# A change to a kernel

A Trainium2 kernel in raw Bass. Each change is traced through the code before it is run; then its result is given, and at the end why.

## The inputs

From the reference program:

~~~python
kernel_name = 'mk_decoder_preln_d1_seqx_r8_65db7a'
~~~

The reference program's inputs, by name, type and shape:

~~~text
x: float32 [16, 64, 512]
ctx_4096: float32 [16, 64, 512]
L0_attn_w_q: float32 [512, 4096]
L0_attn_w_k: float32 [512, 1024]
L0_attn_w_v: float32 [512, 1024]
L0_attn_w_o: float32 [4096, 512]
L0_attn_w_lq: float32 [512, 128]
L0_attn_w_lk: float32 [128, 4096]
L0_attn_w_lv: float32 [512, 4096]
L0_attn_w_lo: float32 [4096, 512]
L0_xattn_Wq: float32 [512, 64]
L0_xattn_Wk: float32 [512, 64]
L0_xattn_Wv: float32 [512, 64]
L0_xattn_Wo: float32 [64, 512]
L0_xattn_bo: float32 [64]
L0_xattn_g: float32 [1, 64, 1]
L0_ffn_w_gate: float32 [1376, 512]
L0_ffn_w_up: float32 [1376, 512]
L0_ffn_w_down: float32 [512, 1376]
L0_ffn_ri_in: int32 [512]
L0_ffn_ri_mid: int32 [1376]
~~~

## The kernel

This version passes the check below. Parts that the changes do not touch are left out, as marked.

~~~python
from contextlib import ExitStack
import numpy as np
import concourse.bass as bass
from concourse import mybir
P = 128
BATCH, SEQ, DM = 16, 64, 512
TOK = BATCH * SEQ
NT = TOK // P
KT = DM // P
HEADS, KVH, HD = 32, 8, 128
GROUP = HEADS // KVH
HB = 2 * GROUP
ITERS = HEADS // HB
SCALE = 1.0 / float(np.sqrt(HD))
WS = 64.0
# ... lines 16 to 25 left out
AX = mybir.AxisListType
# ... lines 27 to 52 left out
        self.engine, self.sem, self.base, self.n = engine, sem, 0, 0
    def link(self, instruction):
        self.mark(instruction)
        self.wait()
# ... lines 57 to 71 left out
def layernorm_stats(dve, chain, nc, X, st, mv, rs, loaded=None):
# ... lines 73 to 105 left out
def attention_phase(nc, X, const, const_in, x_loaded, x_in, w_q, w_k, w_v, w_o, w_lq, w_lk, w_lv, w_lo,
                    idx_in, idx_mid, ri_in_cols, ri_mid_cols, ri_mid_last, wT_blocks, wdT_blocks, scratch, scratch_d,
                    u_stored, sem):
    with ExitStack() as ctx:
        def sb(name, shape, dt=F32):
            return ctx.enter_context(nc.sbuf_tensor(name, shape, dt))
        def ps(name, shape, dt=F32):
            return ctx.enter_context(nc.psum_tensor(name, shape, dt))
# ... lines 114 to 147 left out
        xn = s_sb[:, :, :].rearrange("p a b -> p (a b)").rearrange("p (a b) -> p a b", a=2)
# ... lines 149 to 170 left out
        S = ps("S", [P, 2 * NT, SEQ])
# ... lines 172 to 185 left out
        var_ready, root_ready, xn_ready = sem("var_ready"), sem("root_ready"), sem("xn_ready")
# ... lines 187 to 215 left out
        def _(sp):
# ... lines 217 to 226 left out
            for t in range(NT):
                sp.dma_start(X[:, t, :], x_in[t * P:(t + 1) * P, :]).then_inc(x_loaded[t], 16)
# ... lines 229 to 252 left out
        def _(pool):
# ... lines 254 to 281 left out
            for p, d in enumerate(PAIRS):
# ... lines 283 to 292 left out
                nc.gpsimd.tensor_tensor(unit16[0:d.n, :, 1, 0:d.w], unit_w[0:d.n, :, 0:d.w], unit16[0:d.n, :, 0, 0:d.w],
                                        ALU.subtract).then_inc(u_lo, 1)
# ... lines 295 to 298 left out
        def _(act):
# ... lines 300 to 305 left out
            def unit_round(p):
# ... lines 307 to 309 left out
                nc.scalar.activation(w, w, ACT.Copy, scale=WS, bias=ROUND).then_inc(u_round, 1)
# ... lines 311 to 322 left out
            act.sem_inc(pj_free, 2)
            act.sem_inc(t_free, 2)
# ... lines 325 to 334 left out
            for c in range(2):
                act.wait_ge(lq_psum, c + 1)
                hi_of(LQ[:, 0, c * HALF:(c + 1) * HALF], OB[c][:, :], 1 / WS).then_inc(lq_hi, 1)
# ... lines 338 to 418 left out
        def _(dve):
# ... lines 420 to 436 left out
            for j in range(NT // 2):
                if j >= 1:
                    dve.wait_ge(xt_psum, 2 * j)
                for t in (2 * j, 2 * j + 1):
                    nc.vector.tensor_scalar(xn[:, t % 2, :], X[:, t, :], mv[:, t, 0:1], rs[:, t:t + 1],
                                            ALU.subtract, ALU.mult).then_inc(xn_ready, 1)
# ... lines 443 to 445 left out
                if j == 2:
                    dve.wait_ge(wlq_hi, 1)
                    lo_of(wlq[:, 1], wlq_raw[:, :], wlq[:, 0], WS).then_inc(wlq_lo, 1)
# ... lines 449 to 451 left out
            lo_of(kv16[:, 1], kv_raw[:, :], kv16[:, 0], WS).then_inc(kv_lo, 1)
            for c in range(2):
                dve.wait_ge(lq_hi, c + 1)
                lo_of(LQ[:, 1, c * HALF:(c + 1) * HALF], OB[c][:, :],
                      LQ[:, 0, c * HALF:(c + 1) * HALF], 1 / WS).then_inc(lq_lo, 1)
            for par in range(2):
                dve.wait_ge(wt_hi, par + 1)
                lo_of(w16[:, par, 1], w_raw[:, par], w16[:, par, 0], WS).then_inc(wt_lo, 1)
            def value_lo(values, step, c):
                r = slice(4 * c, 4 * c + 4)
                lo_of(values[:, 1, r, :], PJ[step % 2][:, :].rearrange("p (t d) -> p t d", d=HD),
                      values[:, 0, r, :], 1 / WS).then_inc(value_low, 1)
# ... lines 464 to 480 left out
            def x_add(tile, index):
                dve.wait_ge(out_full, index + 1)
                t = token_tile(tile)
                nc.vector.scalar_tensor_tensor(X[:, t, :], OB[tile % 2][:, :], 1 / WS, X[:, t, :],
                                               ALU.mult, ALU.add).then_inc(x_added, 1)
            def o_low(group):
                for part in range(2):
                    c = slice(part * GROUP, (part + 1) * GROUP)
                    dve.wait_ge(o_hi, 2 * group + part + 1)
                    lo_of(o16[:, 1, c], o_raw[:, part], o16[:, 0, c], WS).then_inc(o_lo, 1)
            def unit_scales(p):
                d = PAIRS[p]
                dve.wait_ge(u_full, p + 1)
                for u in d.parts:
                    ins = nc.vector.tensor_reduce(d.per_block(u_rec, u), d.columns(TBW, u), AX.X, ALU.max,
# ... lines 496 to 500 left out
                nb = slice(0, d.w // QB16)
                nc.vector.tensor_scalar(u_scale[0:d.n, :, nb], u_rec[0:d.n, :, nb], WS / 7.0, WS * TINY,
                                        ALU.mult, ALU.max).then_inc(u_scaled, 1)
                dve.wait_ge(u_scaled, p + 1)
                nc.vector.reciprocal(u_rec[0:d.n, :, nb], u_scale[0:d.n, :, nb]).then_inc(rec_ready, 1)
            def body(it, first, last):
                own.enter(PRO, it, D_BODY)
                for h in range(HB):
                    n = it * HB + h
                    g, a = divmod(h, 4)
                    more = not (last and h == HB - 1)
# ... lines 512 to 518 left out
                    if a == 2 and not (last and g == 1):
                        dve.wait_ge(kv_hi, it * 2 + g + 2)
                        lo_of(kv16[:, 1], kv_raw[:, :], kv16[:, 0], WS).then_inc(kv_lo, 1)
# ... lines 522 to 535 left out
                    own.link(nc.vector.tensor_reduce(rmax[:, :], s_sb[:, :, :], AX.X, ALU.max))
                    nc.vector.tensor_tensor(s_sb[:, :, :], s_sb[:, :, :],
                                            rmax[:, :].unsqueeze(2).to_broadcast([P, 2 * NT, SEQ]),
                                            ALU.subtract).then_inc(shifted, 1)
                    dve.wait_ge(exp_done, n + 1)
                    own.link(nc.vector.tensor_reduce(rsum[:, :], s_sb[:, :, :], AX.X, ALU.add))
                    own.link(nc.vector.reciprocal(rsum[:, :], rsum[:, :]))
                    nc.vector.tensor_tensor(s_sb[:, :, :], s_sb[:, :, :],
                                            rsum[:, :].unsqueeze(2).to_broadcast([P, 2 * NT, SEQ]),
                                            ALU.mult).then_inc(p_ready, 1)
                    if out:
                        x_add(2 * a, out_before(it, h))
                    if not (last and h >= HB - 2):
                        dve.wait_ge(wt_hi, n + 3)
                        lo_of(w16[:, h % 2, 1], w_raw[:, h % 2], w16[:, h % 2, 0], WS).then_inc(wt_lo, 1)
# ... lines 551 to 573 left out
                if last:
# ... lines 575 to 584 left out
        def _(pe):
            PASSES = ((0, 0), (0, 1), (1, 0))
            def project(out, pairs, done=None):
                n, last = 0, None
                for lhs, rhs in pairs:
                    for a, b in PASSES:
                        last = nc.tensor.matmul(out, lhs(a), rhs(b), start=(n == 0), stop=(n == 3 * len(pairs) - 1))
                        n += 1
                return last
# ... lines 594 to 600 left out
            for j in range(NT // 2):
                for b in range(2):
# ... lines 603 to 605 left out
                    for r in range(2):
                        pe.wait_ge(xn_ready, 2 * j + r + 1)
                        for c in (2 * b, 2 * b + 1):
                            ins = nc.tensor.transpose(cols[:, c - 2 * b, :, r, :],
                                                      xn[:, r, c * P:(c + 1) * P], ident)
# ... lines 611 to 668 left out
            def body(it, first, last):
                for h in range(HB):
# ... lines 671 to 673 left out
                    more = not (last and h == HB - 1)
# ... lines 675 to 720 left out
                    for kind in range(2):
                        pe.wait_ge(p_low, 2 * n + kind + 1)
                        for u in range(NT):
                            j, s = divmod(u, 2)
                            vals = v[:, g % 2] if kind == 0 else lv[:, par]
                            for i, (b, c) in enumerate(PASSES):
                                for r in range(2):
                                    rows = slice(64 * r, 64 * r + 64)
# ... lines 729 to 744 left out
def cross_phase(nc, X, const, const_in, gather_rows, ctx_loaded, ctx_in, ctxT_in, WqT, WkT, Wv, WoT, bo, gain, sem):
    with ExitStack() as stack:
        def sb(name, shape, dt=F32):
            return stack.enter_context(nc.sbuf_tensor(name, shape, dt))
        def ps(name, shape, dt=F32):
            return stack.enter_context(nc.psum_tensor(name, shape, dt))
        CH = SEQ
        XH, XD = 8, 64
        HID = XH * XD
        JT = HID // P
        NN = DM // P
# ... lines 756 to 762 left out
        xn = sb("x_xn", [P, DM])
        ctx_raw = sb("x_ctx", [P, NT, DM])
        XS = sb("x_XS", [P, BATCH, DM], F16)
        CS = sb("x_CS", [P, BATCH, DM], F16)
        w_raw = sb("x_wraw", [P, 2, HID])
        w16 = sb("x_w16", [P, 2, 2, HID], F16)
        wv_sb = sb("x_wv", [64, XH, CH])
        wo_sb = sb("x_wo", [64, XH, CH])
        U = sb("x_U_sb", [P, HID])
# ... lines 772 to 774 left out
        ct = sb("x_ct", [P, 2, NN, CH])
        kmax = sb("x_kmax", [P, 2, JT])
        knmax = sb("x_knmax", [P, 2, JT])
        ksum = sb("x_ksum", [P, 2, JT])
        krec = sb("x_krec", [P, JT])
        ek = sb("x_ek", [P, 2, JT, DM])
        eT = sb("x_eT", [P, NN, HID])
        qmax = sb("x_qmax", [P, NN, XH])
        qsum = sb("x_qsum", [P, 2, NN, XH])
        qs = sb("x_qs", [P, 2, NN, HID])
        qT = sb("x_qT", [P, 2, JT, DM])
        GT = sb("x_GT", [P, HID])
        MT = sb("x_MT", [P, 2, JT, CH])
        y = sb("x_y", [P, NT, DM])
# ... lines 789 to 796 stand in the diff
        names = ("wqk_loaded wvo_loaded small_loaded own var_ready root_ready xn_ready xs_hi xs_lo cs_hi cs_lo "
                 "wqk_hi wqk_lo u_full u_ready k_full k_free kneg_ready q_full q_free q_exp "
                 "qrec_ready q_normed t_full t_free g_full gt_ready m_full mt_ready y_full y_free sq_ready "
                 "ss_full rec_ready bc_full bc_free ssroot_ready const2").split()
        s = {n: sem("x_" + n) for n in names}
        ct_loaded = [sem("x_ct_loaded0"), sem("x_ct_loaded1")]
        block = stack.enter_context(nc.Block())
        @block.sync
        def _(sp):
# ... lines 806 to 809 left out
            for t in range(NT):
                sp.dma_start(ctx_raw[:, t, :], ctx_in[t * P:(t + 1) * P, :]).then_inc(ctx_loaded[t], 16)
                if t == 0:
                    sp.dma_start(wv_sb[:, :, :], Wv.rearrange("(h e) c -> e h c", e=XD)).then_inc(s["wvo_loaded"], 16)
                    sp.dma_start(wo_sb[:, :, :], WoT.rearrange("(h e) c -> e h c", e=XD)).then_inc(s["wvo_loaded"], 16)
# ... lines 815 to 828 left out
        def _(act):
            def copy(dst, src, scale=1.0):
                return nc.scalar.activation(dst, src, ACT.Copy, scale=scale)
            act.sem_inc(s["k_free"], 2)
            act.sem_inc(s["t_free"], 2)
            act.wait_ge(s["wqk_loaded"], 64)
            copy(w16[:, :, 0, :], w_raw[:, :, :], WS).then_inc(s["wqk_hi"], 1)
            def context_high(n):
                t, r = divmod(n, 2)
                c = slice(64 * r, 64 * r + 64)
                act.wait_ge(ctx_loaded[t], 32)
                copy(CS[c, n, :], ctx_raw[c, t, :]).then_inc(s["cs_hi"], 1)
            context_high(0)
            context_high(1)
            act.wait_ge(s["var_ready"], 1)
            nc.scalar.activation(rs[:, :], rs[:, :], ACT.Sqrt).then_inc(s["root_ready"], 1)
            def x_high(t):
                act.wait_ge(s["xn_ready"], t + 1)
                for r in range(2):
# ... lines 848 to 859 stand in the diff
            def square(t):
                act.wait_ge(s["y_free"], t + 2)
                act.wait_ge(s["cs_lo"], BATCH)
                nc.scalar.activation(sq[:, t, :], y[:, t, :], ACT.Square).then_inc(s["sq_ready"], 1)
            def root_of(i):
                act.wait_ge(s["ss_full"], 4 * i + 4)
                nc.scalar.activation(root[:, i, :], (KB[0], QB[0])[i][:, :], ACT.Sqrt).then_inc(s["ssroot_ready"], 1)
            def transposed(n, k, dst):
                act.wait_ge(s["t_full"], n * 8 + k + 1)
                copy(dst, TB[k % 2][:, :, :]).then_inc(s["t_free"], 1)
            for j in range(JT):
                if j == 2:
                    x_high(0)
                k_exp(0, 0, j)
# ... lines 874 to 880 stand in the diff
                for par in range(2):
                    n = it * 2 + par
                    more = not (last and par == 1)
                    for k in range(4):
                        transposed(n, k, eT[:, k, :].rearrange("p (a b) -> p a b", b=P))
                        if more and k % 2:
                            k_exp(n + 1, 1 - par, k // 2)
                    if more:
                        q_exp(n + 1, 1 - par, 0)
                        if par == 0 and not last:
# ... lines 891 to 901 left out
                    copy(GT[:, :], GB[:, :]).then_inc(s["gt_ready"], 1)
# ... lines 903 to 917 left out
        def _(pool):
            def norm(n, par, half):
                pool.wait_ge(s["qrec_ready"], n * 2 + half + 1)
                c = slice(2 * half, 2 * half + 2)
                v3 = qs[:, par, c, :].rearrange("p a (h d) -> p (a h) d", d=XD)
                r3 = qsum[:, par, c, :].rearrange("p a h -> p (a h)").unsqueeze(2).to_broadcast([P, 2 * XH, XD])
                nc.gpsimd.tensor_tensor(v3, v3, r3, ALU.mult).then_inc(s["q_normed"], 1)
            def context_low(n):
                t, r = divmod(n, 2)
                a, b = slice(64 * r, 64 * r + 64), slice(64 - 64 * r, 128 - 64 * r)
# ... lines 928 to 933 stand in the diff
            norm(0, 0, 1)
            pool.wait_ge(s["q_normed"], 2)
            context_low(2)
# ... lines 937 to 953 stand in the diff
            def normed(t):
                if not (type(t) is int and t == 0):
                    dve.wait_ge(s["xs_lo"], 2 * t)
                    dve.wait_ge(s["xs_hi"], 2 * t)
                mean = mv[:, bass.ds(t, 1), 0:1].rearrange("p o n -> p (o n)")
                nc.vector.tensor_scalar(xn[:, :], row(X[:, bass.ds(t, 1), :]), mean, rs[:, bass.ds(t, 1)],
                                        ALU.subtract, ALU.mult).then_inc(s["xn_ready"], 1)
            def x_low(t):
                dve.wait_ge(s["xn_ready"], t + 1)
                for r in range(2):
                    a, b = slice(64 * r, 64 * r + 64), slice(64 - 64 * r, 128 - 64 * r)
# ... lines 965 to 981 stand in the diff
                c = slice(2 * half, 2 * half + 2)
                v3 = qs[:, par, c, :].rearrange("p a (h d) -> p (a h) d", d=XD)
                r2 = qsum[:, par, c, :].rearrange("p a h -> p (a h)")
                own.link(nc.vector.tensor_reduce(r2, v3, AX.X, ALU.add))
                nc.vector.reciprocal(r2, r2).then_inc(s["qrec_ready"], 1)
            for t in range(NT):
                if t == 3:
                    dve.wait_ge(s["wqk_hi"], 1)
                    nc.vector.scalar_tensor_tensor(w16[:, :, 1, :], w_raw[:, :, :], WS, w16[:, :, 0, :],
                                                   ALU.mult, ALU.subtract).then_inc(s["wqk_lo"], 1)
# ... lines 992 to 1012 stand in the diff
                    .then_inc(s["y_free"], 1)
            def inverse_norm(i):
                dve.wait_ge(s["ssroot_ready"], i + 1)
                own.link(nc.vector.tensor_scalar(root[:, i, :], root[:, i, :], 1e-12, None, ALU.max))
                nc.vector.reciprocal(root[:, i, :], root[:, i, :]).then_inc(s["rec_ready"], 1)
            def body(it, first, last):
                own.enter(PRO, it, BODY)
                for par in range(2):
                    n = it * 2 + par
# ... lines 1022 to 1047 stand in the diff
                        ins = nc.vector.tensor_tensor(
                            MT[c, par, :, :], GB[c, :].rearrange("p (j a o) -> p j a o", a=2, o=CH)[:, :, r, :],
                            krec[c, :].unsqueeze(2).to_broadcast([64, JT, CH]), ALU.mult)
                    ins.then_inc(s["mt_ready"], 1)
                    if more:
                        q_sum(n + 1, 1 - par, 1)
                if not last:
                    assert own.n == BODY, (own.n, BODY)
# ... lines 1056 to 1060 left out
            for t in range(NT):
# ... lines 1062 to 1064 left out
                ins = nc.vector.scalar_tensor_tensor(scaled[:, t % 2, :], y[:, t, :], g8[:, :], (KB[1], QB[1])[t % 2][:, :],
                                                     ALU.mult, ALU.mult)
                ins.then_inc(s["bc_free"], 1)
                dve.wait_ge(s["bc_free"], t + 3)
                own.mark(nc.vector.tensor_tensor(X[:, t, :], X[:, t, :], scaled[:, t % 2, :], ALU.add))
            own.wait()
        @block.tensor
        def _(pe):
            pe.wait_ge(s["wqk_lo"], 1)
            def k_proj(n, j):
                if j == 0:
                    pe.wait_ge(s["cs_lo"], n + 1)
                pe.wait_ge(s["k_free"], n * JT + j + 1)
                mov = CS[:, bass.ds(n, 1), :].rearrange("p o n -> p (o n)")
                for a in range(2):
                    ins = nc.tensor.matmul(KB[j % 2][:, :], w16[:, 1, a, j * P:(j + 1) * P], mov,
                                           start=(a == 0), stop=(a == 1))
                ins.then_inc(s["k_full"], 1)
# ... lines 1083 to 1089 stand in the diff
                ins.then_inc(s["q_full"], 1)
            def k_transposes(n, par, k):
                pe.wait_ge(s["t_free"], n * 8 + k + 1)
                for j in range(JT):
                    ins = nc.tensor.transpose(TB[k % 2][:, j, :], ek[:, par, j, k * P:(k + 1) * P], ident)
                ins.then_inc(s["t_full"], 1)
            def q_transposes(n, par, k):
                pe.wait_ge(s["t_free"], n * 8 + 4 + k + 1)
                for i in range(NN):
                    ins = nc.tensor.transpose(TB[k % 2][:, i, :], qs[:, par, i, k * P:(k + 1) * P], ident)
                ins.then_inc(s["t_full"], 1)
            for j in range(JT):
                k_proj(0, j)
            for i in range(NN):
                q_proj(0, i)
            pe.wait_ge(s["wvo_loaded"], 32)
            for h in range(XH):
                for r in range(2):
                    ins = nc.tensor.matmul(GB[64 * r:64 * r + 64, h * CH:(h + 1) * CH], wv_sb[:, h, :], wo_sb[:, h, :],
                                           start=True, stop=True)
            ins.then_inc(s["u_full"], 1)
            def out_pair(it):
# ... lines 1112 to 1114 left out
                for j in range(JT):
                    for par in range(2):
                        ins = nc.tensor.matmul(YB[64 * par:64 * par + 64, :], MT[:, par, j, :], qT[:, par, j, :],
                                               start=(j == 0), stop=(j == JT - 1))
                ins.then_inc(s["y_full"], 1)
            def squares(t):
                pe.wait_ge(s["sq_ready"], t + 1)
                r = 32 * (t % 4)
                nc.tensor.matmul((KB[0], QB[0])[t // 4][r:r + 32, :], ones2, sq[:, t, :],
                                 start=True, stop=True).then_inc(s["ss_full"], 1)
            def broadcast(t):
# ... lines 1126 to 1128 left out
                nc.tensor.matmul((KB[1], QB[1])[t % 2][:, :], pick2[r:r + 32, :], root[r:r + 32, t // 4, :],
                                 start=True, stop=True).then_inc(s["bc_full"], 1)
            def body(it, first, last):
                for par in range(2):
                    n = it * 2 + par
                    more = not (last and par == 1)
# ... lines 1135 to 1139 left out
                    pe.wait_ge(s["k_free"], n * JT + JT + 2)
                    for k in range(NN):
                        k_transposes(n, par, k)
                    if par == 0 and not first:
                        out_pair(it - 1)
                    if more:
                        k_proj(n + 1, 2)
                        k_proj(n + 1, 3)
                        q_proj(n + 1, 2)
                        q_proj(n + 1, 3)
# ... lines 1150 to 1156 stand in the diff
                        pe.wait_ge(s["u_ready"], 1)
                    pe.wait_ge(s["t_free"], n * 8 + 4 + 2)
                    pe.wait_ge(ct_loaded[par], (it + 1) * 16)
                    pe.wait_ge(s["mt_ready"], n + 1)
                    for k in range(2):
                        for r in range(2):
                            ins = nc.tensor.matmul(GB[64 * r:64 * r + 64, :], ct[:, par, 2 * r + k, :], eT[:, 2 * r + k, :],
                                                   start=(k == 0), stop=(k == 1))
                    ins.then_inc(s["g_full"], 1)
                    pe.wait_ge(s["q_normed"], n * 2 + 2)
# ... lines 1167 to 1169 left out
                    for j in range(JT):
                        ins = nc.tensor.matmul(GB[:, j * P:(j + 1) * P], GT[:, j * P:(j + 1) * P],
                                               U[:, j * P:(j + 1) * P], start=True, stop=True)
# ... lines 1173 to 1187 left out
SPLIT = 128
# ... lines 1189 to 1193 left out
def weight_phase(nc, X, st, mv, rs, const, w16, wd16, halves, g_mid, scratch_d, sem):
    with ExitStack() as stack:
        def sb(name, shape, dt=F32):
            return stack.enter_context(nc.sbuf_tensor(name, shape, dt))
        def ps(name, shape, dt=F32):
            return stack.enter_context(nc.psum_tensor(name, shape, dt))
# ... lines 1200 to 1202 left out
        BB = [ps(f"p_BB{i}", [P, 2, KT, P], F16) for i in range(NB)]
# ... lines 1204 to 1249 left out
        def _(dve):
            own = Chain(dve, own_sem)
            tiles = list(range(NT))
            for b in range(1, len(BACK), 2):
                while tiles and b < 10:
                    own.mark(layernorm_tile(nc, X, st, tiles.pop(0)))
# ... lines 1256 to 1265 left out
def round_fp8(nc, own, y, m):
    own.link(nc.vector.tensor_scalar(m.bitcast(I32), y.bitcast(I32), EXPONENT, None, ALU.bitwise_and))
    own.link(nc.vector.tensor_scalar(m, m, 2.0 ** -6, R4, ALU.max, ALU.mult))
    own.link(nc.vector.tensor_tensor(y, y, m, ALU.add))
    own.link(nc.vector.tensor_tensor(y, y, m, ALU.subtract))
def transposed_parts(c):
    return [(P, 4, 4 * c)] if c < 2 else [(P, FT - 9, 8), (rows_of(FT - 1), 1, FT - 1)]
def feed_forward_phase(nc, X, st, mv, rs, const, const_in, space, w16, wd16, ri_in, out, sem):
    with ExitStack() as stack:
        def sb(name, shape, dt=F32):
            return stack.enter_context(nc.sbuf_tensor(name, shape, dt))
        def ps(name, shape, dt=F32):
            return stack.enter_context(nc.psum_tensor(name, shape, dt))
# ... lines 1279 to 1284 left out
        NC = FF // CW
# ... lines 1286 to 1290 left out
        xn = sb("f_xn", [P, 2, DM])
# ... lines 1292 to 1301 left out
        m2 = sb("f_m2", [P, SPLIT])
# ... lines 1303 to 1307 left out
        XP = slice(DM, 2 * DM)
# ... lines 1309 to 1320 left out
        TB = [ps(f"f_TB{i}", [P, 4, P]) for i in range(3)]
        GA = [ps(f"f_GA{i}", [P, DM]) for i in range(2)]
        UA = [ps(f"f_UA{i}", [P, DM]) for i in range(2)]
        YB = ps("f_YB", [P, DM])
        names = ("idx const own hot_ready xn_ready xt_full xt_ready xp_full xp_read gmax_ready gall_ready "
# ... lines 1326 to 1330 left out
        def _(sp):
            sp.dma_start(ri_raw[:, :], ri_in.rearrange("(o n) -> o n", o=1).to_broadcast([P, DM])).then_inc(s["idx"], 16)
            sp.dma_start(iota[:, :], const_in[:, C_IOTA:C_IOTA + KT]).then_inc(s["const"], 16)
            with sp.Fori(0, NT) as t:
                sp.wait_ge(s["y_read"], t + 1)
                sp.dma_start(out[bass.ts(t, P), :], X[:, bass.ds(t, 1), :].rearrange("p o n -> p (o n)"))\
# ... lines 1337 to 1339 left out
        def _(pool):
# ... lines 1341 to 1344 left out
            for t in range(NT):
                pool.wait_ge(s["mt_ready"], t + 1)
                own.link(nc.gpsimd.tensor_tensor(xq[:, :], xq[:, :], mm[:, 0, 0:DM], ALU.add))
                own.link(nc.gpsimd.tensor_tensor(xq[:, :], xq[:, :], mm[:, 0, 0:DM], ALU.subtract))
                nc.gpsimd.tensor_tensor(blocks(xq[:, :]), blocks(xq[:, :]), spread(scale[:, :], P, NB), ALU.mult)\
# ... lines 1350 to 1353 left out
        def _(act):
            def copy(dst, src, scale=1.0):
                return nc.scalar.activation(dst, src, ACT.Copy, scale=scale)
            for t in range(NT):
                act.wait_ge(s["xt_full"], t + 1)
                copy(xT[t], TB[t % 2][:, :, :]).then_inc(s["xt_ready"], 1)
            for t in range(NT):
                act.wait_ge(s["xp_full"], t + 1)
                copy(H[:, t, XP], GA[t % 2][:, :]).then_inc(s["xp_read"], 1)
            def high(t):
                act.wait_ge(s["at_full"], t + 1)
                copy(A16[:, 0, :, bass.ts(t, P)], TB[0][:, :, :]).then_inc(s["a_hi"], 1)
            def body(t, last):
                for c in range(NC):
                    if c == NC - 1 and not last:
                        high(t + 1)
                    act.wait_ge(s["gu_full"], t * NC + c + 1)
                    nc.scalar.activation(th[:, c % 2, :], GA[c % 2][:, 0:CW], ACT.Tanh, scale=0.5 / WS)\
# ... lines 1372 to 1382 left out
            for t in range(NT):
                if t + 1 < NT:
                    magnitude(t + 1)
                for c in range(3):
                    act.wait_ge(s["ht_full"], t * 3 + c + 1)
                    for n, w, lo in transposed_parts(c):
                        ins = copy(hT[0:n, 0, lo:lo + w, :], TB[c][0:n, lo - 4 * c:lo - 4 * c + w, :])
                    ins.then_inc(s["ht_hi"], 1)
        @block.vector
        def _(dve):
            own = Chain(dve, s["own"])
            dve.sem_inc(s["gu_free"], 2)
            for t in range(NT):
                if t >= 2:
                    dve.wait_ge(s["xt_full"], t - 1)
                nc.vector.tensor_scalar(xn[:, t % 2, :], X[:, t, :], mv[:, t, 0:1], rs[:, t:t + 1],
                                        ALU.subtract, ALU.mult).then_inc(s["xn_ready"], 1)
                dve.wait_ge(s["xn_ready"], t + 1)
                own.mark(nc.vector.tensor_reduce(gmax[:, t:t + 1], xn[:, t % 2, :], AX.X, ALU.max,
# ... lines 1402 to 1410 left out
            nc.vector.tensor_reduce(g1[:, :], gmax[:, :], AX.X, ALU.max).then_inc(s["gmax_ready"], 1)
            dve.wait_ge(s["gall_ready"], 1)
            own.link(nc.vector.tensor_scalar(floor[:, :], gall[:, :], 1 / GSCALE, TINY, ALU.mult, ALU.max))
            own.link(nc.vector.tensor_scalar(floor[:, :], floor[:, :], TINY, None, ALU.mult))
            def scales(dst_s, dst_r, amax_, floor_):
                own.link(nc.vector.tensor_scalar(dst_s, amax_, 1 / FP8_MAX, floor_, ALU.mult, ALU.max))
                own.link(nc.vector.reciprocal(dst_r, dst_s))
            def second(rest, floor_):
                nb = SPLIT // QB16
                own.link(nc.vector.tensor_reduce(o_amax[:, 0, :], blocks(rest), AX.X, ALU.max,
                                                 apply_absolute_value=True))
                scales(o_amax[:, 1, :], o_amax[:, 2, :], o_amax[:, 0, :], floor_)
                own.link(nc.vector.tensor_tensor(blocks(rest), blocks(rest), spread(o_amax[:, 2, :], P, nb), ALU.mult))
                round_fp8(nc, own, rest, m2[:, :])
                own.link(nc.vector.tensor_tensor(blocks(rest), blocks(rest), spread(o_amax[:, 1, :], P, nb), ALU.mult))
            def a_lo(t):
                dve.wait_ge(s["a_hi"], t + 1)
                nc.vector.tensor_tensor(A16[:, 1, :, bass.ts(t, P)], TB[0][:, :, :], A16[:, 0, :, bass.ts(t, P)],
                                        ALU.subtract).then_inc(s["a_lo"], 1)
            def token_ratios(t):
# ... lines 1431 to 1434 left out
                own.link(nc.vector.tensor_reduce(amax[:, :], xb, AX.X, ALU.max, apply_absolute_value=True))
                scales(scale[:, :], rec[:, :], amax[:, :], floor[:, :])
                own.link(nc.vector.tensor_tensor(blocks(xq[:, :]), xb, spread(rec[:, :], P, NB), ALU.mult))
            def token_rounding():
                own.link(nc.vector.tensor_scalar(mm[:, 0, 0:DM].bitcast(I32), xq[:, :].bitcast(I32), EXPONENT, None,
                                                 ALU.bitwise_and))
                nc.vector.tensor_scalar(mm[:, 0, 0:DM], mm[:, 0, 0:DM], 2.0 ** -6, R4, ALU.max, ALU.mult)\
                    .then_inc(s["mt_ready"], 1)
            def token_products(t):
                dve.wait_ge(s["xq_rounded"], t + 1)
                own.link(nc.vector.tensor_tensor(res[:, :], row(H[:, bass.ds(t, 1), 2 * DM - SPLIT:2 * DM]),
                                                 xq[:, DM - SPLIT:], ALU.subtract))
# ... lines 1447 to 1454 left out
            BODY = 4 + 1 + 1 + 9 + NC
            def hidden(t, c):
                dve.wait_ge(s["th_ready"], t * NC + c + 1)
                own.link(nc.vector.scalar_tensor_tensor(gate[:, c % 2, :], th[:, c % 2, :], 1.0, GA[c % 2][:, 0:CW],
                                                        ALU.add, ALU.mult))
                ht = row(H[:, bass.ds(t, 1), c * CW:(c + 1) * CW])
                nc.vector.scalar_tensor_tensor(ht, gate[:, c % 2, :], 0.5 / WS / WS, UA[c % 2][:, 0:CW],
                                               ALU.mult, ALU.mult).then_inc(s["gu_free"], 1)
            def largest(t, c):
                dve.wait_ge(s["gu_free"], t * NC + c + 3)
                hb = H[:, bass.ds(t, 1), (c - 1) * CW:(c + 1) * CW].rearrange("p o (b e) -> p (o b) e", e=QB16)
                nc.vector.tensor_reduce(row(hmax[:, bass.ds(t, 1), (c - 1) * CW // QB16:(c + 1) * CW // QB16]),
                                        hb, AX.X, ALU.max, apply_absolute_value=True).then_inc(s["max_ready"], 1)
            def body(t, last):
                own.enter(PRO, t, BODY)
                if not last:
# ... lines 1471 to 1474 left out
                if not last:
# ... lines 1476 to 1478 left out
                if not last:
# ... lines 1480 to 1482 left out
                assert last or own.n == BODY, (own.n, BODY)
# ... lines 1484 to 1486 left out
            PRO1 = PRO + BODY * (NT - 1) + own.n
            own.enter(PRO1, 0, 0)
            dve.wait_ge(s["max_ready"], 2 * NT)
            nc.vector.tensor_reduce(h1[:, :], hmax[:, :, :], AX.XY, ALU.max).then_inc(s["hmax_ready"], 1)
            own.link(nc.vector.tensor_copy(h_split[:, :, :], H[:, :, FF - SPLIT:]))
            dve.wait_ge(s["hall_ready"], 1)
            own.link(nc.vector.tensor_scalar(gm[:, 0:1], hall[:, :], 1 / GSCALE, TINY, ALU.mult, ALU.max))
            own.link(nc.vector.tensor_scalar(hfloor[:, :], gm[:, 0:1], TINY, None, ALU.mult))
            own.link(nc.vector.reciprocal(gm[:, 1:2], gm[:, 0:1]))
            own.link(nc.vector.tensor_scalar(gm[:, 2:3], gm[:, 0:1], 1 / WS, None, ALU.mult))
            scales(hs[:, 0], hs[:, 1], hmax[:, :, :], hfloor[:, :])
            nc.vector.tensor_scalar(hs[:, 2], hs[:, 0], gm[:, 1:2], None, ALU.mult).then_inc(s["scales_ready"], 1)
            dve.wait_ge(s["scales_ready"], 1)
            def x_add(t):
                dve.wait_ge(s["y_full"], t + 1)
                nc.vector.scalar_tensor_tensor(X[:, t, :], YB[:, :], gm[:, 2:3], X[:, t, :], ALU.mult, ALU.add)\
                    .then_inc(s["y_read"], 1)
            def h_lo(t):
                for c in range(3):
                    dve.wait_ge(s["ht_hi"], t * 3 + c + 1)
                    for n, w, lo in transposed_parts(c):
                        ins = nc.vector.tensor_tensor(hT[0:n, 1, lo:lo + w, :], TB[c][0:n, lo - 4 * c:lo - 4 * c + w, :],
                                                      hT[0:n, 0, lo:lo + w, :], ALU.subtract)
                    ins.then_inc(s["ht_lo"], 1)
            def over_scale(t):
                own.link(nc.vector.tensor_tensor(blocks(H[:, t, :]), blocks(H[:, t, :]), spread(hs[:, 1, t, :], P, NBH),
                                                 ALU.mult))
                nc.vector.tensor_scalar(mm[:, t % 2, :].bitcast(I32), H[:, t, :].bitcast(I32), EXPONENT, None,
                                        ALU.bitwise_and).then_inc(s["e_ready"], 1)
            def quantise(t):
# ... lines 1517 to 1529 left out
                nc.vector.scalar_tensor_tensor(hq[:, FF - SPLIT:], res[:, :], gm[:, 1:2], hq[:, FF - SPLIT:],
                                               ALU.mult, ALU.add).then_inc(s["hq_ready"], 1)
# ... lines 1532 to 1544 left out
        def _(pe):
            PASSES = ((0, 0), (0, 1), (1, 0))
            for t in range(NT):
                pe.wait_ge(s["xn_ready"], t + 1)
# ... lines 1549 to 1609 left out
def decoder_layer(nc, const_in, x_in, ctx_in, ctxT_in, w_q, w_k, w_v, w_o, w_lq, w_lk, w_lv, w_lo,
# ... lines 1611 to 1613 left out
    with ExitStack() as ctx:
        def sem(name):
            return ctx.enter_context(nc.semaphore(name))
        tile_loaded = [sem(f"tile_loaded{t}") for t in range(NT)]
        X = ctx.enter_context(nc.sbuf_tensor("X", [P, NT, DM], F32))
# ... lines 1619 to 1627 left out
        g_mid = [sem("p_g_mid0"), sem("p_g_mid1")]
# ... lines 1629 to 1642 left out
        weight_phase(nc, X, st, mv, rs, const, w16, wd16, halves, g_mid, scratch_d, sem)
        feed_forward_phase(nc, X, st, mv, rs, const, const_in, gathered[:, :, :], w16, wd16, ri_in, out, sem)
# ... lines 1645 to 1681 left out
~~~

## The check

Each version is built for the chip and then run in the instruction-level simulator with its race detector on. The run must end, and the outputs must be finite and agree with the reference within bounds. A version can fail by a data race, a semaphore race, a deadlock, NaN or inf, wrong values, a read of memory that it has not written, or a refusal by the build. The simulator fills memory that was never written with NaN and refuses most reads of bytes that still belong to an earlier tile.

## Change 1, to the kernel above

~~~diff
--- before.py
+++ after.py
@@ -789,8 +789,9 @@
         sq = ctx_raw
         root = ek[:, 0, 0:2, :]
         scaled = ek[:, 0, 2:4, :]
-        KB = [ps(f"x_KB{i}", [P, DM]) for i in range(2)]
-        QB = [ps(f"x_QB{i}", [P, DM]) for i in range(2)]
+        KBS, QBS = ps("x_KB", [P, 2, DM]), ps("x_QB", [P, 2, DM])
+        KB = [KBS[:, i] for i in range(2)]
+        QB = [QBS[:, i] for i in range(2)]
         TB = [ps(f"x_TB{i}", [P, 4, P]) for i in range(2)]
         GB = ps("x_GB", [P, DM])
         YB = ps("x_YB", [P, DM])
@@ -848,12 +849,12 @@
                     c = slice(64 * r, 64 * r + 64)
                     copy(row(XS[c, bass.ds(2 * t + r, 1), :]), xn[c, :]).then_inc(s["xs_hi"], 1)
             def k_exp(n, par, j):
-                act.wait_ge(s["kneg_ready"], n * JT + j + 1)
+                act.wait_ge(s["kneg_ready"], n * 2 + j // 2 + 1)
                 nc.scalar.activation(ek[:, par, j, :], KB[j % 2][:, :], ACT.Exp, scale=1 / WS,
                                      bias=knmax[:, par, j:j + 1],
                                      accum_out=ksum[:, par, j:j + 1]).then_inc(s["k_free"], 1)
             def q_exp(n, par, half):
-                act.wait_ge(s["q_free"], n * NN + 2 * half + 2 + 2)
+                act.wait_ge(s["q_free"], n * 2 + half + 1 + 1)
                 c = slice(2 * half, 2 * half + 2)
                 nc.scalar.activation(qs[:, par, c, :], qs[:, par, c, :], ACT.Exp, scale=1 / WS)\
                     .then_inc(s["q_exp"], 1)
@@ -874,7 +875,7 @@
             for half in range(2):
                 q_exp(0, 0, half)
             act.wait_ge(s["u_full"], 1)
-            copy(U[:, :], GB[:, :]).then_inc(s["u_ready"], 1)
+            copy(U[:, :], GB[:, :], XD ** -0.5).then_inc(s["u_ready"], 1)
             context_high(2)
             context_high(3)
             def body(it, first, last):
@@ -928,6 +929,15 @@
                 pool.wait_ge(s["cs_hi"], n + 1)
                 nc.gpsimd.tensor_tensor(CS[b, n, :], ctx_raw[a, t, :], CS[a, n, :], ALU.subtract).then_inc(s["cs_lo"], 1)
                 pool.wait_ge(s["cs_lo"], n + 1)
+            def x_low(t):
+                pool.wait_ge(s["q_normed"], 4 * t - 1)
+                pool.wait_ge(s["xn_ready"], t + 1)
+                for r in range(2):
+                    a, b = slice(64 * r, 64 * r + 64), slice(64 - 64 * r, 128 - 64 * r)
+                    pool.wait_ge(s["xs_hi"], 2 * t + r + 1)
+                    nc.gpsimd.tensor_tensor(XS[b, 2 * t + r, :], xn[a, :], XS[a, 2 * t + r, :],
+                                            ALU.subtract).then_inc(s["xs_lo"], 1)
+                    pool.wait_ge(s["xs_lo"], 2 * t + r + 1)
             for n in range(2):
                 context_low(n)
             norm(0, 0, 0)
@@ -937,17 +947,21 @@
             context_low(3)
             for i in range(4):
                 norm(1 + i // 2, 1 - i // 2, i % 2)
+                if i == 0:
+                    x_low(1)
                 pool.wait_ge(s["q_normed"], 3 + i)
                 for n in range(3 * i + 4, 3 * i + 7):
                     context_low(n)
             for n in range(3, BATCH):
                 norm(n, n % 2, 0)
+                if n % 2 and n < BATCH - 1:
+                    x_low(n // 2 + 1)
                 norm(n, n % 2, 1)
                 gather_rows(pool, range(2 * (n - 3), min(2 * (n - 2), 2 * FT)))
         @block.vector
         def _(dve):
             own = Chain(dve, s["own"])
-            dve.sem_inc(s["q_free"], 2)
+            dve.sem_inc(s["q_free"], 1)
             dve.sem_inc(s["y_free"], 1)
             dve.sem_inc(s["mt_ready"], 1)
             dve.sem_inc(s["bc_free"], 2)
@@ -965,17 +979,20 @@
                     dve.wait_ge(s["xs_hi"], 2 * t + r + 1)
                     nc.vector.tensor_tensor(row(XS[b, bass.ds(2 * t + r, 1), :]), xn[a, :],
                                             row(XS[a, bass.ds(2 * t + r, 1), :]), ALU.subtract).then_inc(s["xs_lo"], 1)
-            def k_max(n, par, j):
-                dve.wait_ge(s["k_full"], n * JT + j + 1)
-                own.link(nc.vector.tensor_reduce(kmax[:, par, j:j + 1], KB[j % 2][:, :], AX.X, ALU.max))
-                nc.vector.tensor_scalar(knmax[:, par, j:j + 1], kmax[:, par, j:j + 1], -1 / WS, None,
+            def k_max(n, par, half):
+                dve.wait_ge(s["k_full"], n * JT + 2 * half + 2)
+                c = slice(2 * half, 2 * half + 2)
+                own.link(nc.vector.tensor_reduce(kmax[:, par, c], KBS[:, :, :], AX.X, ALU.max))
+                nc.vector.tensor_scalar(knmax[:, par, c], kmax[:, par, c], -1 / WS, None,
                                         ALU.mult).then_inc(s["kneg_ready"], 1)
-            def q_shift(n, par, i):
-                dve.wait_ge(s["q_full"], n * NN + i + 1)
-                v3 = QB[i % 2][:, :].rearrange("p (h d) -> p h d", d=XD)
-                own.link(nc.vector.tensor_reduce(qmax[:, i, :], v3, AX.X, ALU.max))
-                nc.vector.tensor_tensor(qs[:, par, i, :].rearrange("p (h d) -> p h d", d=XD), v3,
-                                        qmax[:, i, :].unsqueeze(2).to_broadcast([P, XH, XD]),
+            def q_shift(n, par, half):
+                dve.wait_ge(s["q_full"], n * NN + 2 * half + 2)
+                c = slice(2 * half, 2 * half + 2)
+                v3 = QBS[:, :, :].rearrange("p i (h d) -> p (i h) d", d=XD)
+                m2 = qmax[:, c, :].rearrange("p i h -> p (i h)")
+                own.link(nc.vector.tensor_reduce(m2, v3, AX.X, ALU.max))
+                nc.vector.tensor_tensor(qs[:, par, c, :].rearrange("p i (h d) -> p (i h) d", d=XD), v3,
+                                        m2.unsqueeze(2).to_broadcast([P, 2 * XH, XD]),
                                         ALU.subtract).then_inc(s["q_free"], 1)
             def q_sum(n, par, half):
                 dve.wait_ge(s["q_exp"], n * 2 + half + 1)
@@ -992,21 +1009,18 @@
                 own.mark(layernorm_tile(nc, X, st, t))
             layernorm_finish(own, nc, st, mv, rs).then_inc(s["var_ready"], 1)
             k_max(0, 0, 0)
-            k_max(0, 0, 1)
             dve.wait_ge(s["root_ready"], 1)
             own.link(nc.vector.reciprocal(rs[:, :], rs[:, :]))
             normed(0)
-            k_max(0, 0, 2)
-            k_max(0, 0, 3)
+            k_max(0, 0, 1)
             x_low(0)
             dve.wait_ge(s["small_loaded"], 64)
             own.link(nc.vector.tensor_scalar(g8[:, :], g_raw[:, :], float(np.sqrt(CH)), None, ALU.mult))
-            for i in range(NN):
-                q_shift(0, 0, i)
-                if i % 2:
-                    q_sum(0, 0, i // 2)
+            for half in range(2):
+                q_shift(0, 0, half)
+                q_sum(0, 0, half)
             PRO = own.n
-            BODY = 2 * (JT + NN + 2) + 2 * 2
+            BODY = 2 * (2 + 2 + 2) + 2
             def read_y(it):
                 dve.wait_ge(s["y_full"], it + 1)
                 nc.vector.tensor_scalar(row(y[:, bass.ds(it, 1), :]), YB[:, :], bo_sb[:, :], None, ALU.add)\
@@ -1022,26 +1036,19 @@
                     more = not (last and par == 1)
                     if more:
                         k_max(n + 1, 1 - par, 0)
-                        k_max(n + 1, 1 - par, 1)
                         q_shift(n + 1, 1 - par, 0)
-                        q_shift(n + 1, 1 - par, 1)
                     if par == 0 and not last:
                         normed(it + 1)
                     if more:
-                        k_max(n + 1, 1 - par, 2)
-                        k_max(n + 1, 1 - par, 3)
+                        k_max(n + 1, 1 - par, 1)
                         q_sum(n + 1, 1 - par, 0)
-                        q_shift(n + 1, 1 - par, 2)
-                        q_shift(n + 1, 1 - par, 3)
+                        q_shift(n + 1, 1 - par, 1)
                     if par == 0 and not first:
                         read_y(it - 1)
-                    if par == 0 and not last:
-                        x_low(it + 1)
                     if not more:
                         inverse_norm(0)
                     dve.wait_ge(s["k_free"], n * JT + JT + 2)
                     own.link(nc.vector.reciprocal(krec[:, :], ksum[:, par, :]))
-                    own.link(nc.vector.tensor_scalar(krec[:, :], krec[:, :], XD ** -0.5, None, ALU.mult))
                     dve.wait_ge(s["m_full"], n + 1)
                     for r in range(2):
                         c = slice(64 * r, 64 * r + 64)
@@ -1083,7 +1090,7 @@
             def q_proj(n, i):
                 if i == 0:
                     pe.wait_ge(s["xs_lo"], n + 1)
-                pe.wait_ge(s["q_free"], n * NN + i + 1)
+                pe.wait_ge(s["q_free"], n * 2 + i // 2 + 1)
                 stat = XS[:, bass.ds(n, 1), i * P:(i + 1) * P].rearrange("p o n -> p (o n)")
                 for a in range(2):
                     ins = nc.tensor.matmul(QB[i % 2][:, :], stat, w16[:, 0, a, :], start=(a == 0), stop=(a == 1))
@@ -1150,7 +1157,7 @@
                     else:
                         pe.wait_ge(s["const2"], 16)
                         pe.wait_ge(s["k_free"], BATCH * JT + 2)
-                        pe.wait_ge(s["q_free"], BATCH * NN + 2)
+                        pe.wait_ge(s["q_free"], BATCH * 2 + 1)
                         for t in range(4):
                             squares(t)
                     if first and par == 0:
~~~

### Trace

1. The hunks, in order.
 - PSUM: `KB`, `QB` become views of `KBS`, `QBS`, each `[P, 2, DM]` fp32.
 - `k_exp` waits on `kneg_ready` at `n*2 + j//2 + 1`; `q_exp` on `q_free` at `n*2 + half + 2`.
 - The copy to `U` gains scale `XD ** -0.5`.
 - Pool gains `x_low(t)`, placed at i == 0 and at odd n below 15.
 - The DVE presets `q_free` to 1, not 2.
 - `k_max` and `q_shift` work on halves (two banks).
 - The DVE prologue is regrouped and `BODY` becomes 14.
 - The DVE body loses `x_low(it + 1)` and the `krec` scaling.
 - PE: `q_proj` waits at `n*2 + i//2 + 1`; the tail waits at `BATCH*2 + 1`.

2. PSUM layout. `KBS` takes 2*512*4 = 4096 bytes, two banks, and `QBS` the same. `TB` takes two banks, `GB` one, `YB` one: 16 KiB in all, exactly eight banks, as before. Each view `KBS[:, i]` is one 2 KiB bank, so a matmul still targets one bank and `start` clears only that bank. Indexing a view again, as in `KB[j % 2][:, :]`, has the same form as `root[:, i, :]`, where `root` is itself a slice of `ek`. The only operand kind new in this phase is a DVE read over two PSUM banks, and the Trainium skill, under "Advanced Engine Details and Errata", says trn2 can read several PSUM banks in one instruction.

3. Shapes. `tensor_reduce(kmax[:, par, c], KBS[:, :, :])` takes [128,2,512] to [128,2]. In `q_shift`, `QBS` viewed as `p (i h) d` is [128,16,64] and is contiguous; `m2` is [128,16], and the destination is [128,16,64]. The subtraction has one PSUM input and one SBUF input, so the one-PSUM-input rule holds. Both outputs are fp32 in SBUF.

4. Can `k_max` read a bank that PE or ACT is using? At n=0, half 0 waits `k_full >= 2`. `k_proj(0,2)` waits `k_free >= 3`, that is preset 2 plus `k_exp(0,0)`, which waits `kneg_ready >= 1`. That increment follows `own.link` on the reduction, so both bank reads are over. Half 1 waits `k_full >= 4`; `k_proj(0,3)` needed `k_free >= 4`, so `k_exp(0,1)` has finished. At n=7, half 0 waits `k_full >= 30`, and `k_proj(7,1)` waited `k_free >= 30` = 2+28, so `k_exp(6,3)` is over. PE, DVE and ACT are never together in one bank of `KBS`.

5. `q_free`. After `q_shift(n, half)` it holds 1+2n+half+1. `q_proj(0,0)` and `(0,1)` need 1 (the preset); `(0,2)` and `(0,3)` need 2, that is `q_shift(0,0)`. `q_proj(7,0)` needs 15 = `q_shift(6,1)` done. `q_exp(7,1)` needs 16+1 = 17, and `q_shift(7,1)` gives 1+14+2 = 17. The tail waits for 33 = 1+32. `k_free` in the tail is unchanged at 66. The counts agree everywhere.

6. Can the pairing deadlock the prologue? PE runs `k_proj(0,0)` and `(0,1)`; DVE `k_max(0,0,0)`; ACT `k_exp` j=0 and 1 on `kneg_ready` 1; then PE projects 2 and 3. ACT's `x_high(0)` before j=2 needs `xn_ready` 1, and `normed(0)` stands before `k_max(0,0,1)` on the DVE. `k_exp(0,2)` needs `kneg_ready` 2, which follows. Then `x_low(0)`, `q_shift(0,0,0)`, `q_sum` and `q_exp` alternate without a cycle.

7. The body, n=0. DVE `k_max(1,·,0)` needs `k_full` 6. The PE lines just before the k_transposes are left out; ACT calls `k_exp(n + 1, 1 - par, 0)` between transposes, and the printed later calls start at j=2, so j=0 and 1 stand in those lines or earlier. DVE `k_max(1,·,1)` needs `k_proj(1,3)`, which needs `k_exp(1,1)`, which needs only `kneg_ready` 3. ACT reaches it after `transposed(0,3)`, and PE issues those transposes before projections 2 and 3. `q_shift(·,1)` needs `q_proj` 2 and 3, whose `q_free` wait is met by half 0.

8. `own` count. Per parity: k_max 2, q_shift 2, q_sum 2, krec 1 = 7, so 14 per body. `BODY = 2 * (2 + 2 + 2) + 2` = 14. The assertion holds, and `PRO` is taken from `own.n`.

9. Pool `x_low(t)`, coverage. i=0 gives t=1; n=3,5,...,13 give t=2..7; the DVE keeps t=0. All eight are written. The `q_normed` wait: t=1 needs 3, and norms issued are 2+1 = 3; n=3 needs 7 = 2*3+1; n=13 needs 27 = 2*13+1. Each is met by norms already issued.

10. Legality on Pool. The operands are SBUF only, fp32 minus fp16 to fp16, reading partitions `a` and writing `b`, as in `context_low`. `XS[a]` comes from ACT, ordered by `xs_hi >= 2t+r+1`; `xn` comes from the DVE, ordered by `xn_ready >= t+1`. The Trainium skill's "GPSIMD Engine Reference" warns that consecutive Pool instructions are no barrier between cores; `x_low` reads nothing a Pool instruction wrote, and waits for its own `xs_lo` after each write.

11. Is `xn` overwritten while Pool reads it? `normed(t)` waits `xs_lo >= 2t` and `xs_hi >= 2t`, for example 4 at t=2, which covers Pool's `x_low(1)`. Could the two incrementers of `xs_lo` mix? Pool's first increment needs `xn_ready` 2, and `normed(1)` gave that only after `xs_lo >= 2` from the DVE. So all increments are in one order, and PE's `xs_lo >= n+1` has one meaning.

12. Deadlock through Pool. `q_proj(2,0)`, at n=1, needs `xs_lo` 3, from Pool after `norm(1,·,0)`; its `qrec_ready` comes from `q_sum(1,·,0)` at n=0. `x_low(1)` also needs ACT's `x_high(1)`, which needs `normed(1)`, issued by the DVE at n=0 before that q_sum. For t=2, Pool must first pass `context_low(15)`, which needs `cs_hi` 16, before `q_proj(4,0)` at n=3. The `context_high` calls after 3 are left out. They index the Python list `ctx_loaded[t]`, whereas the middle bodies take register-style indices such as `bass.ds(it, 1)`, which points to the first body. Middle trip t=4: `x_low(4)` stands at n=7 after `norm(7,·,0)`, with inputs from n=6, before `q_proj(8,0)`. `gather_rows` is hidden, but was already ahead of the norms.

13. Scale. `copy(U, GB, 0.125)` replaces the factor on `krec`. M is `GT` times `U` and then times `krec`, so the factor is linear, and 0.125 is a power of two. `krec` remains linked before the `MT` products. `ksum[:, par]` is complete at `k_free >= n*JT+JT+2`.

14. Buffer reuse. `q_shift(n+1)` overwrites `qs[1-par]` after `q_full`, and PE issued those projections after `q_transposes(n-1)`. `knmax[1-par]` was last read by `k_exp(n-1)`, already counted in `k_free` for later projections.

15. Weighing: no fault follows from the printed lines. The riskiest new access is Pool's read of `xn`, closed by `dve.wait_ge(s["xs_lo"], 2 * t)` in `normed`; the two-bank read is closed by the `k_free` chain. The residual doubt is the hidden placement of `context_high` relative to `x_low(2)`. The forecast is a pass.

Verdict before the run: it passes the check (chance of passing: 88 in 100).

### Result

The version failed with a data race.

~~~text
RaceCondition: Serialization hazard (Pool instruction with Q7 core 4 reading SBUF partitions 64-79 then Pool instruction with Q7 core 0 reading SBUF partitions 64-79): the earlier instruction completes at semaphore $164 >= 64 and engine Pool has only waited for $164 >= 0 when the current instruction issues; two Q7 cores both reading, or both writing, the same 16 SBUF partitions at the same time can corrupt data and hang the Pool engine (seen on trn2 hardware). Make the Pool engine wait for the earlier instruction's completion before it issues the current one.
Earlier instruction:
I-16065 :  PL DMACopy out=[dt.float16@p_gathered_set+3072:[[22528, 128], [1, 1024]]] in=[dt.float16@scratch0_set:[[1024, 1376], [1, 1024]], dt.int32@p_idx_mid_set+3:[[11, 128], [1, 1]], R[Pool_last_index_16063]] queue=qPoolDynamic mode=Copy oob_is_err=True cce_op=AluOpType.bypass single_packet=False ant_dge_precooked=False  update:S[p_g_mid0]+=16
Current instruction:
I-16074 :  PL TensorTensor wait:S[x_xs_hi]>=8 out=[dt.float16@x_XS_set+3584:[[8192, 64], [1, 512]]] in=[dt.float32@x_xn_set+32768:[[512, 64], [1, 512]], dt.float16@x_XS_set+527872:[[8192, 64], [1, 512]]] op=AluOpType.subtract  update:S[x_xs_lo]++1
~~~

## Trying a fix

The earlier instruction is a gather from `gather_rows`: cores 4 to 7 read the indices `p_idx_mid` on partitions 64-127. The current one writes `XS` column 3584 / 512 = 7, so it is `x_low(3)`, r == 1, at n = 5. Its inputs start at partition 64, where cores count from 0, so core 0 reads 64-79 too. Gathers 0 to 3 were issued at n = 3 and 4; Pool has waited for none of `p_g_mid0` (64 = 4 * 16). `q_normed` and `xs_lo` order only norms and `x_low`. The new call of `x_low` in the loop sets it off; n = 7 to 13 repeat it. Every gather must complete before such a read or be issued after it. `g_mid` is not a parameter of `cross_phase`, so the gathers move behind `x_low(7)`.

~~~diff
--- before.py
+++ after.py
@@ -958,5 +958,6 @@
                     x_low(n // 2 + 1)
                 norm(n, n % 2, 1)
-                gather_rows(pool, range(2 * (n - 3), min(2 * (n - 2), 2 * FT)))
+                if n >= BATCH - 3:
+                    gather_rows(pool, range(8 * (n - BATCH + 3), min(8 * (n - BATCH + 4), 2 * FT)))
         @block.vector
         def _(dve):
~~~

The last `x_low` stands at n = 13 before the first gather and waits for its own `xs_lo`, so no half-partition Pool read follows an open gather in this loop. The index row has 11 columns, so `2 * FT` is 22: the ranges 0-7, 8-15 and 16-21 issue each gather once, in the old order. The norms start at partition 0 and keep their cores aligned. The risks are eight gathers queued together and left-out lines in the next phase. Chance of passing: 85 in 100.

The patched version passed the check.

The run confirms, in the check and not on a chip, that with every gather issued after `x_low(7)` the hazard is gone. The patch cures the fault and keeps `x_low` on Pool. It gives up interleaving gathers with the iterations n = 3 to 12. That `2 * FT` is 22 was likely, read from the message's index row, since the line that sets `FT` is left out. The body of `gather_rows` and lines of the next phase are left out too, so that the regrouped calls are safe there rests on the run and not on printed lines.

## Why change 1 failed

The message gives the rule: in a Pool compute instruction the Q7 cores are counted from the operand's start partition (core 0 reads 64-79 here), and two cores both reading, or both writing, the same 16 partitions at once is a hazard, even without a data dependence. Before the change the printed Pool compute of this phase after the gathers was `norm`, which starts at partition 0. The hazard is real on trn2.

The trace in hindsight. Step 10 went wrong. It called the access legal "as in `context_low`" and argued that "`x_low` reads nothing a Pool instruction wrote". Only stale reads were tested; two cores reading the same partitions was never asked.

The comparison also hid the timing. Every `context_low` is issued before the n=3 loop that holds the printed `gather_rows` call, and its waits on `q_normed` and `cs_lo` separate it from its Pool neighbours.

Step 12 noted that `gather_rows` "was already ahead of the norms". That is a deadlock argument, and says nothing about a new partition-64 operand behind a gather. The printed loop showed the exposure: no wait in `x_low` names a gather's semaphore.

Step 15 repeated the error of step 10: the `xs_lo` wait in `normed` guards only against overwriting `xn`, not against another Pool read of the same partitions.

To carry over. When work on partition-shifted operands is moved to Pool, list every earlier Pool instruction still in flight, indirect DMAs with their index reads included. Where one of them has a different Q7 core reading the same 16 partitions as the moved instruction, or both write them, Pool must wait for the earlier one's completion, or the earlier one must be issued only after the moved instruction has completed. Pool instructions whose cores line up on the shared partitions do not have this hazard.
